# A change to a kernel

A Trainium2 kernel in raw Bass. Each change is traced through the code before it is run; then its result is given, and at the end why.

## The inputs

From the reference program:

~~~python
kernel_name = 'mk_xattn_ffn_d2_seqx_r8_7f0c51'
~~~

The reference program's inputs, by name, type and shape:

~~~text
x: float32 [32, 128, 128]
ctx_1024: float32 [32, 77, 128]
mask_1x1xSxS2_ik0: int32 [1, 1, 128, 77]
L0_xattn_wq: float32 [1024, 128]
L0_xattn_wk: float32 [256, 128]
L0_xattn_wv: float32 [256, 128]
L0_xattn_wo: float32 [128, 1024]
L0_xattn_q_norm_w: float32 [64]
L0_xattn_k_norm_w: float32 [64]
L0_ffn_wg: float32 [8, 128]
L0_ffn_w1: float32 [8, 256, 128]
L0_ffn_w3: float32 [8, 256, 128]
L0_ffn_w2: float32 [8, 128, 256]
L1_xattn_w_q: float32 [128, 128]
L1_xattn_w_k: float32 [128, 128]
L1_xattn_w_v: float32 [128, 128]
L1_xattn_w_o: float32 [128, 128]
L1_ffn_wqkv: float32 [2, 128, 1536]
L1_ffn_q_scale: float32 [2, 64]
L1_ffn_k_scale: float32 [2, 64]
L1_ffn_wo: float32 [2, 512, 128]
L1_ffn_ln_g: float32 [2, 128]
L1_ffn_ln_b: float32 [2, 128]
L1_ffn_w1: float32 [2, 128, 682]
L1_ffn_b1: float32 [2, 682]
L1_ffn_w2: float32 [2, 341, 128]
L1_ffn_b2: float32 [2, 128]
~~~

## The kernel

This version passes the check below. Parts that the changes do not touch are left out, as marked.

~~~python
from contextlib import ExitStack
import numpy as np
import concourse.bass as bass
from concourse import mybir
F32 = mybir.dt.float32
F32R = mybir.dt.float32r
BF16 = mybir.dt.bfloat16
I32 = mybir.dt.int32
U32 = mybir.dt.uint32
ALU = mybir.AluOpType
ACT = mybir.ActivationFunctionType
AX = mybir.AxisListType
NB = 32
T = 128
D = 128
SK = 77
# ... lines 17 to 20 left out
DEPTH, HL, DL = 2, 8, 64
WINDOW = 64
# ... lines 23 to 26 left out
ST = 8
# ... lines 28 to 38 left out
class It:
# ... lines 40 to 42 left out
    def b(self, lag):
        if self.static and not 0 <= self.i - lag < self.n:
            return None
        return self.i - lag
    def m(self, lag, size):
        return (self.phase - lag) % size
    def seen(self, lag):
        return not self.static or self.i >= lag
    def upto(self, lag, base=0):
        last = min(self.i - lag, self.n - 1) if self.static else self.i - lag
        return last + base + 1
# ... lines 54 to 72 left out
def past(b):
    return type(b) is not int or b >= 0
def nth(n, j, k):
    return (n - 1) * k + j
def count(b, j=1, k=1, base=0):
    return (b + base) * k + j
def program(nc, out, x_in, ctx_in, mask_in, wq0_in, wkv0_in, wo0_in, nrm0_in, wg_in, w1e_in, w3e_in, w2e_in,
            l1_in, wqkv_in, qks_in, wol_in, lng_in, w1l_in, b1l_in, w2l_in,
            ident_in, band_in, rot_in, keyi_in, head_in):
    with ExitStack() as ctx:
# ... lines 83 to 86 left out
        def at(name, shape, dt=F32):
            size = 2 if dt == BF16 else 4
            for n in shape[1:]:
                size *= n
            t = nc.alloc_sbuf_tensor_at(name, shape, dt, offset=room[0])
            room[0] += (size + 31) // 32 * 32
            assert room[0] <= nc.sbuf_usable_end, name
            return t
        R = [ctx.enter_context(nc.psum_tensor(f"slot{i}", [128, 2, 512], F32)) for i in range(4)]
        def bank(k):
            return R[k // 2][:, k % 2, :]
        X = at("X", [128, NB, D])
# ... lines 99 to 167 left out
        st = at("st", [128, ST, 6])
# ... lines 169 to 190 left out
        H2 = at("H2", [128, NB, D])
# ... lines 192 to 204 left out
        a["sqk"] = at("a_sqk", [128, 256])
        a["kr"] = at("a_kr", [128, 256])
# ... lines 207 to 210 left out
        a["rq"] = at("a_rq", [128, 2, 16])
        a["rk"] = at("a_rk", [128, 4])
        a["kn"] = at("a_kn", [128, 4, 2, 64])
        a["v"] = at("a_vt", [128, 4, 256])
        a["kb"] = at("a_kb", [128, 2, 4, 2 * SK])
# ... lines 216 to 222 stand in the diff
        a["rc"] = at("a_rc", [128, 16])
        a["pT"] = at("a_pT", [128, 16, 128])
# ... lines 225 to 284 left out
        def S(name):
            if name not in made:
                made[name] = sem(name)
            return made[name]
        def load(e):
# ... lines 290 to 295 left out
            e.dma_start(X[:, 0:NB // 2, :], x_in[:, 0:half].rearrange("p (b d) -> p b d", d=D)).then_inc(S("x0_in"), 16)
# ... lines 297 to 312 left out
        def split_act(e):
# ... lines 314 to 318 left out
            for k in range(4):
                e.activation(bandb[:, k, :], band[:], ACT.Copy).then_inc(S("high"), 1)
# ... lines 321 to 324 left out
        def split_expert_act(e, n):
            e.wait_ge(S(f"stage{n}_in"), 32)
            e.activation(half_of_experts(w13[0], n), staged_experts(n), ACT.Copy).then_inc(S("high"), 1)
# ... lines 328 to 331 left out
        def split_dve(e):
# ... lines 333 to 338 left out
            e.memset(a["kb"][:], 0.0).then_inc(S("const"), 1)
# ... lines 340 to 346 left out
            e.tensor_tensor(a["wqk"][:], nrm0[:, 0:1], nrm0[:, 1:2], ALU.mult).then_inc(S("const"), 1)
# ... lines 348 to 351 left out
        def first_stats(e, n):
            b = n * ST
            e.wait_ge(S(f"x{2 * b // NB}_in"), 16)
            for u in range(ST):
                e.bn_stats(st[:, u, :], X[:, b + u, :]).then_inc(S("stat0"), 1)
            for u in range(ST):
                e.wait_ge(S("stat0"), b + u + 1)
                e.bn_aggr(agg[:, u, :], st[:, u, :]).then_inc(S("stat"), 1)
# ... lines 360 to 376 left out
        def rows(ap, b):
            return ap[:, bass.ds(b, 1), :]
        def apart(e):
            e.sem_inc(S("apart"), 1)
# ... lines 381 to 386 left out
        def a_tensor(e):
# ... lines 388 to 390 left out
            def router(it):
                b5, b6 = it.b(5), it.b(6)
# ... lines 393 to 399 stand in the diff
                    e.wait_ge(S("r_v"), count(b6, 4, 4))
                    e.wait_ge(S("r_M"), count(b6))
                    e.wait_ge(S("r_Ms"), count(b6))
                    e.matmul(R[0][:, 0, 160:192], upper[:], r_["M"][:].rearrange("p a b -> p (a b)"), start=True, stop=False)
                    for j in range(GB):
                        for k in range(j):
                            e.matmul(R[0][:, 0, 160 + NE * j:168 + NE * j], onesb[:], r_["M"][:, k, :], start=False, stop=False)
                        mm = e.matmul(R[0][:, 0, 160 + NE * j:168 + NE * j], onesb[:], r_["Ms"][:, half_of(it, 6), :],
                                      start=False, stop=(j == GB - 1))
                    mm.then_inc(S("r_pf"), 4)
                if b5 is not None:
                    e.wait_ge(S("r_v"), count(b5, 1, 4))
                    e.transpose(R[0][:, 0, 0:128], r_["xn"][:, it.m(5, 8), :], ident[:]).then_inc(S("r_p"), 1)
            def logits(it):
                b = it.b(5)
                if b is not None:
                    e.wait_ge(S("r_v"), count(b, 2, 4))
                    e.matmul(R[0][:, 0, 128:128 + NE], r_["xT"][:], wg[:], start=True, stop=True).then_inc(S("r_p"), 1)
            def turned(it, half):
                b, slot = it.b(3), (2, 3)[half]
                if half == 0:
                    if it.seen(3):
                        e.wait_ge(S("ac_expa"), it.upto(3))
                else:
                    if it.seen(3):
                        e.wait_ge(S("ac_expb"), it.upto(3))
                e.wait_ge(S(("ac_na", "ac_nb")[half]), count(b))
                for c in range(8):
# ... lines 428 to 434 stand in the diff
                        e.wait_ge(S("ac_v"), it.upto(1))
                    if it.static:
                        if it.seen(2):
                            e.wait_ge(S("a_qTe"), it.upto(2))
                        if it.seen(4):
                            e.wait_ge(S("ac_oTe"), it.upto(4))
# ... lines 441 to 457 stand in the diff
                    if routed and it.b(5) is not None:
                        e.wait_ge(S("r_v"), count(it.b(5), 4, 4))
# ... lines 460 to 465 left out
            def body(it):
                b = it.b(2)
                if b is not None:
                    if it.seen(4):
                        e.wait_ge(S("ac_oTe"), it.upto(4))
# ... lines 471 to 477 stand in the diff
                    mm.then_inc(S("a_qT"), 1)
                b = it.b(1)
                if b is not None:
                    p = it.m(1, 2)
                    if it.seen(5):
# ... lines 483 to 513 stand in the diff
                                e.wait_ge(S("ac_pTa"), it.upto(3))
# ... lines 515 to 541 stand in the diff
                    mm.then_inc(S("a_pj"), 1)
                output(it)
# ... lines 544 to 576 left out
        def a_scalar(e):
            def body(it):
                b = it.b(2)
                if b is not None:
                    e.wait_ge(S("a_qT"), count(b))
                    e.activation(a["qT"][:].rearrange("p (a c) t -> p a (c t)", a=2), R[1][:], ACT.Copy).then_inc(S("a_qTe"), 1)
                b = it.b(1)
                if b is not None:
                    e.wait_ge(S("a_pj"), count(b, 1, 3))
# ... lines 586 to 591 stand in the diff
                    e.activation(a["pT"][0:SK, 0:8, :].rearrange("p (a c) t -> p a (c t)", a=2), R[2][0:SK, :, :], ACT.Copy)\
# ... lines 593 to 601 stand in the diff
                        e.wait_ge(S("a_qT"), count(b - 1))
                    e.activation(a["q"][:].rearrange("p (a b) -> p a b", a=2), R[0][:], ACT.Copy).then_inc(S("a_ev"), 1)
                b = it.b(2)
                if b is not None:
                    e.wait_ge(S("a_nma"), count(b))
                    exponentials(e, a, 2, 0, 4, SK, S("ac_expa"), a["rq"][:, it.m(2, 2), :])
                if it.static and it.i == NB + 2:
                    e.activation(g_["s"][:, 0, 0:2], eps[:, 0, :], ACT.Silu)
                b = it.b(3)
                if b is not None:
# ... lines 612 to 617 stand in the diff
                    exponentials(e, a, 3, 1, 4, SK, S("ac_expb"), a["rq"][:, it.m(2, 2), :])
                if it.static and 2 <= it.i <= 3:
# ... lines 620 to 630 left out
        def exponentials(e, t, slot, half, nbank, nk, done, scale=None, head=lambda h: h):
            for k in range(2 * nbank):
                h = 2 * nbank * half + k
                i = e.activation(t["p"][:, h, :], R[slot][:, k // nbank, nk * (k % nbank):nk * (k % nbank) + nk], ACT.Exp,
                                 bias=t["nm"][:, h:h + 1], scale=1.0 if scale is None else scale[:, head(h):head(h) + 1])
            i.then_inc(done, 1)
        def normalize(e, t, h, nk):
            p = t["p"][:, h, :]
            return e.tensor_tensor(p, p, t["rc"][:, h].unsqueeze(2).to_broadcast([128, h.stop - h.start, nk]), ALU.mult)
        def layernorm(e, src, dst, b, m):
            return e.tensor_scalar(dst[:, m:m + 1, :], rows(src, b), mv[:, bass.ds(b, 1), 0:1].rearrange("p a b -> p (a b)"),
                                   rs[:, bass.ds(b, 1)], ALU.subtract, ALU.mult)
        def a_vector(e):
            e.wait_ge(S("rs"), 1)
            def largest(b, it, half, slot):
# ... lines 646 to 655 stand in the diff
            def chosen(b):
                e.wait_ge(S("r_v"), count(b, 4, 4))
                e.tensor_copy(r_["id"][:, bass.ds(b - 3, GB), :], r_["ix"][:, :, 0:2]).then_inc(S("r_g"), 4)
                e.tensor_tensor(r_["dl"][:, bass.ds(b - 3, GB)], r_["mx"][:, :, 1], r_["mx"][:, :, 0], ALU.subtract)\
# ... lines 660 to 666 left out
            def places(b, h, p):
# ... lines 668 to 670 left out
                e.tensor_reduce(r_["red"][:], r_["M"][:].rearrange("p a b -> p b a"), AX.X, ALU.add).then_inc(S("r_g"), 4)
# ... lines 672 to 678 left out
                e.tensor_reduce(r_["pr"][:, bass.ds(b - 3, GB), :], r_["t"][:], AX.X, ALU.add).then_inc(S("r_g"), 16)
                e.wait_ge(S("r_g"), after_group(b, 8))
                e.tensor_copy(r_["ps"][:, p, :, :], r_["pr"][:, bass.ds(b - 3, GB), :]).then_inc(S("r_at"), 4)
            def tables(h):
# ... lines 683 to 688 left out
                e.tensor_reduce(w["nt"][:], w["gt"][:], AX.X, ALU.add).then_inc(S("h_"), 1)
                e.wait_ge(S("h_"), 9 * h + 1)
                e.tensor_tensor(w["cm"][:], order[:], w["nt"][:].unsqueeze(1).to_broadcast([128, NE, NE]), ALU.mult).then_inc(S("h_"), 1)
                e.wait_ge(S("h_"), 9 * h + 2)
                e.tensor_reduce(w["cu"][:], w["cm"][:], AX.X, ALU.add).then_inc(S("h_"), 1)
# ... lines 694 to 697 left out
                e.tensor_reduce(w["et"][:], w["ge"][:], AX.X, ALU.add).then_inc(S("h_"), 1)
            def tables_rest(h):
                w = h_
                n = slice(NT * h, NT * h + NT)
                e.tensor_tensor(w["gn"][:], w["ge"][:], w["nt"][:].unsqueeze(1).to_broadcast([128, NT, NE]), ALU.mult).then_inc(S("h_"), 1)
                e.wait_ge(S("h_"), 9 * h + 6)
                e.tensor_reduce(w["st"][:], w["gn"][:], AX.X, ALU.add).then_inc(S("h_"), 1)
                e.tensor_scalar(table["expert"][:, n], w["et"][:], float(NE - 1), None, ALU.min).then_inc(S("r_tab"), 1)
                e.wait_ge(S("h_"), 9 * h + 7)
                e.tensor_tensor(w["of"][:], tile[:], w["st"][:], ALU.subtract).then_inc(S("h_"), 1)
                e.wait_ge(S("h_"), 9 * h + 8)
                e.tensor_scalar(w["of"][:], w["of"][:], 128.0, None, ALU.mult).then_inc(S("h_"), 1)
# ... lines 710 to 718 left out
            def answers(h):
# ... lines 720 to 729 left out
                e.tensor_reduce(w["sh"][:], w["eq"][:], AX.X, ALU.add).then_inc(S("r_w"), 1)
# ... lines 731 to 733 left out
            def sums(b, half):
                h = slice(8 * half, 8 * half + 8)
                e.wait_ge(S(("ac_expa", "ac_expb")[half]), count(b))
                e.tensor_reduce(a["sum"][:, h], a["p"][:, h, :], AX.X, ALU.add).then_inc(S("a_sum"), 1)
                e.wait_ge(S("a_sum"), count(b, 1 + 2 * half, 4))
                e.reciprocal(a["rc"][:, h], a["sum"][:, h]).then_inc(S("a_sum"), 1)
            def row_normed(it):
                b5 = it.b(5)
                if b5 is not None:
                    e.wait_ge(S("ac_rs"), count(b5))
                    if past(b5 - 8):
                        e.wait_ge(S(f"r_sc{it.m(5, 8)}"), 4 * (b5 - it.m(5, 8)))
                    apart(e)
                    layernorm(e, X, r_["xn"], b5, it.m(5, 8)).then_inc(S("r_v"), 1)
            def row_turned(it):
                b5 = it.b(5)
                if b5 is not None:
                    e.wait_ge(S("r_p"), count(b5, 1, 2))
                    e.tensor_copy(r_["xT"][:], R[0][:, 0, 0:128]).then_inc(S("r_v"), 1)
            def row_chosen(it):
                b5, m = it.b(5), it.m(5, 4)
                if b5 is not None:
                    e.wait_ge(S("r_p"), count(b5, 2, 2))
                    apart(e)
                    e.max(r_["mx"][:, m, :], R[0][:, 0, 128:128 + NE]).then_inc(S("r_v"), 1)
                    e.wait_ge(S("r_v"), count(b5, 3, 4))
                    apart(e)
                    e.max_index(r_["ix"][:, m, :], r_["mx"][:, m, :], R[0][:, 0, 128:128 + NE]).then_inc(S("r_v"), 1)
# ... lines 762 to 769 left out
            def second_half(it):
                b = it.b(3)
                if b is not None:
                    e.wait_ge(S("ac_PTb"), count(b))
                    e.tensor_copy(a["pT"][0:SK, 8:16, :].rearrange("p (a c) t -> p a (c t)", a=2), R[3][0:SK, :, :])\
                        .then_inc(S("ac_pTb"), 1)
            def added(it):
                b = it.b(4)
                if b is not None:
                    e.wait_ge(S("ac_wo"), count(b))
                    e.tensor_tensor(rows(X, b), rows(X, b), R[0][:, 0:1, 0:128], ALU.add).then_inc(S("ac_add"), 1)
            def measured(it):
                b = it.b(4)
                if b is not None:
                    e.wait_ge(S("ac_add"), count(b))
                    apart(e)
                    e.bn_stats(st[:, 0, :], rows(X, b)).then_inc(S("ac_bn"), 1)
                    stats_tail(e, b, S("ac_bn"), S("ac_ag"), S("ac_ve"))
            def body(it):
# ... lines 789 to 809 stand in the diff
                group_placed(it)
                group_chosen(it)
                b = it.b(2)
                if b is not None:
                    largest(b, it, 1, 3)
                b = it.b(1)
                if b is not None:
                    e.wait_ge(S("a_var"), count(b, 3, 4))
                    if past(b - 1):
                        e.wait_ge(S("a_rq"), count(b - 1))
                    e.tensor_scalar(a["vvq"][:], a["ssq"][:], 1.0 / DH0, RMS_EPS, ALU.mult, ALU.add)\
                        .then_inc(S("a_var"), 1)
# ... lines 822 to 824 left out
                b = it.b(0)
                if b is not None:
                    e.wait_ge(S("ac_xTp"), count(b))
                    if it.b(1) is not None:
                        e.wait_ge(S("a_pj"), count(it.b(1), 3, 3))
                    e.tensor_copy(a["xT"][0][:, it.m(0, 2), :], R[0][:, 1, 384:512]).then_inc(S("ac_xh"), 1)
                    e.wait_ge(S("ac_xh"), count(b))
                    e.tensor_tensor(a["xT"][1][:, it.m(0, 2), :], R[0][:, 1, 384:512],
                                    a["xT"][0][:, it.m(0, 2), :].bitcast(F32), ALU.subtract).then_inc(S("ac_xl"), 1)
# ... lines 834 to 850 stand in the diff
                        split_expert_dve(e, it.i - 2)
                    if it.i < NB // ST - 1:
# ... lines 853 to 858 left out
            def shares():
# ... lines 860 to 864 left out
                e.tensor_tensor(r_["w"][:, 1, :], r_["dn"][:], r_["w"][:, 0, :], ALU.mult).then_inc(S("r_w"), 1)
# ... lines 866 to 896 left out
        def stats_tail(e, b, bn, ag, vs, k=1, j=0, base=0):
            e.wait_ge(bn, count(b, j + 1, k, base))
            apart(e)
            e.bn_aggr(agg[:, 0, :], st[:, 0, :]).then_inc(ag, 1)
            e.wait_ge(ag, count(b, j + 1, k, base))
            e.tensor_tensor(rows(mv, b), agg[:, 0:1, :], eps[:, 0:1, :], ALU.add).then_inc(vs, 1)
        def root(e, b):
            apart(e)
            return e.tensor_tensor(rs[:, bass.ds(b, 1)], mv[:, bass.ds(b, 1), 1:2].rearrange("p a b -> p (a b)"),
                                   nhalf[:, 0:1], ALU.pow)
# ... lines 907 to 910 left out
        def scatter(e, it):
            b = it.b(10)
            if b is not None:
                j = it.m(10, GB)
                e.wait_ge(S("r_at"), b + (GB - j))
                apart(e)
                for k in range(2):
                    e.indirect_dma_start(xs[half_of(it, 10)][:, :],
                                         bass.IndirectOffsetOnAxis(ap=r_["ps"][:, it.m(10, 8) // GB, j, k:k + 1], axis=0),
                                         r_["xn"][:, it.m(10, 8), :], None).then_inc(S(f"r_sc{it.m(10, 8)}"), 16)
        def a_pool(e):
            e.wait_ge(S("ctx_in"), 16)
# ... lines 923 to 962 stand in the diff
                if h == 0:
                    e.wait_ge(S("cleared1"), 16)
            pipeline(e, NB, 16, 8, body, [A_PART], cleared)
        def split_context(e, t, it, b):
            m = it.m(0, 4)
            if past(it.i - 4):
                e.wait_ge(S("a_pj"), count(it.i - 4, 2, 3))
            e.tensor_copy(t["c"][0][:, m:m + 1, :], rows(ctx_sb, b)).then_inc(S("ac_ch"), 1)
            e.wait_ge(S("ac_ch"), count(b))
            apart(e)
            e.tensor_tensor(t["c"][1][:, m:m + 1, :], rows(ctx_sb, b), t["c"][0][:, m:m + 1, :].bitcast(F32),
                            ALU.subtract).then_inc(S("ac_cl"), 1)
        LAST = SEG * NT - 1
        def first_batch(it, lag, upto=0):
            return it.static and 0 <= it.i - lag <= upto
        def tile_bank(it):
            return bank(1) if it.static else bank(it.m(0, 2))
        def b_tensor(e):
            t = g_
            expert_of = [e.alloc_register(f"expert_of{j}") for j in range(8)]
            def body(it):
                b = it.b(0)
                if b is not None:
                    m = it.m(0, 4)
# ... lines 987 to 992 stand in the diff
                    else:
                        e.wait_ge(S("b_xl"), count(b - 2))
# ... lines 995 to 997 left out
                if b is not None:
# ... lines 999 to 1002 left out
                    if past(b - 2):
# ... lines 1004 to 1034 left out
        def b_scalar(e):
            t = g_
            def body(it):
                b = it.b(0)
                if b is not None:
# ... lines 1040 to 1043 left out
                    e.activation(t["xT"][0][:, q, :], tile_bank(it)[:, 0:128], ACT.Copy).then_inc(S("b_xh"), 1)
# ... lines 1045 to 1050 left out
                if b is not None:
# ... lines 1052 to 1055 left out
                    e.activation(t["gT"][:, q, :, :].rearrange("p a b -> p (a b)"), bank(4 + q)[:, 0:256], ACT.Copy).then_inc(S("b_gT"), 1)
# ... lines 1057 to 1081 left out
        def b_sync(e):
# ... lines 1083 to 1106 left out
            def between(part):
                if part == 0:
                    routed(1)
# ... lines 1110 to 1236 left out
        def c_vector(e):
            t = c_
            e.wait_ge(S("r_w"), 11)
            def largest(b, half, slot):
                s = R[slot][:, :, 0:4 * SK].rearrange("p a (j k) -> p a j k", k=SK)
                e.wait_ge(S(("ac_Sa", "ac_Sb")[half]), count(b, base=NB))
                e.tensor_reduce(t["nm"][:, 8 * half:8 * half + 8], s, AX.X, ALU.max, negate=True)\
                    .then_inc(S(("ac_mxa", "ac_mxb")[half]), 1)
# ... lines 1245 to 1279 left out
                    e.tensor_tensor(t["kb"][0][:, it.m(3, 2), :, :], t["kh"][:].bitcast(F32).unsqueeze(1).to_broadcast([128, 4, SK]),
                                    blocks, ALU.mult)
                    e.wait_ge(S("c_sp"), count(b, 2, 3))
                    e.tensor_tensor(t["kb"][1][:, it.m(3, 2), :, :], t["kl"][:].unsqueeze(1).to_broadcast([128, 4, SK]),
                                    blocks, ALU.mult).then_inc(S("c_sp"), 1)
# ... lines 1285 to 1311 left out
        def c_pool(e):
# ... lines 1313 to 1320 left out
            def second_half(part):
                if part == 0:
                    for m in range(2):
                        e.wait_ge(S(f"b_out{m}"), 16 * SEG * NT // 4)
# ... lines 1325 to 1378 left out
        def da_tensor(e, l):
            t, B = d, NB * l
            def body(it):
# ... lines 1382 to 1385 left out
                if b is not None:
                    if it.seen(5):
                        e.wait_ge(S("d_exp"), it.upto(5, B))
# ... lines 1389 to 1394 left out
                if b is not None:
                    if it.seen(6):
                        e.wait_ge(S("d_div"), nth(it.upto(6, B), 2, 2))
# ... lines 1398 to 1402 left out
                if b is not None:
# ... lines 1404 to 1407 left out
                    if it.seen(7):
                        e.wait_ge(S("d_add"), it.upto(7, B))
# ... lines 1410 to 1412 left out
                if b is not None:
# ... lines 1414 to 1416 left out
                    for h in range(HL):
                        o = DL * (h % 2)
                        mm = e.matmul(R[2][:, h % 2, 128 * (h // 2):128 * (h // 2) + 128], t["qT"][o:o + DL, h // 2, :],
                                      t["qT"][o:o + DL, 4 + h // 2, :], start=False, stop=(h >= HL - 2))
                    mm.then_inc(S("d_S"), 1)
                b = it.b(6)
                if b is not None:
                    if it.seen(7):
                        e.wait_ge(S("d_add"), it.upto(7, B))
                    if it.seen(1):
                        e.wait_ge(S("d_hl"), it.upto(1, B))
                    e.wait_ge(S("d_div"), count(b, 2, 2, base=B))
# ... lines 1429 to 1434 stand in the diff
                    if first_batch(it, 2):
                        slot_free(e, l, 0)
                    elif past(b - 1):
# ... lines 1438 to 1444 left out
                    elif not first_batch(it, 2):
                        e.wait_ge(S("d_v"), count(b - 1, base=B))
# ... lines 1447 to 1459 stand in the diff
                    for c in range(4):
                        mm = e.matmul(R[1][:, 1, 0:128], t["oT"][:, c, :], wol[:, l, c, :], start=(c == 0), stop=(c == 3))
                    mm.then_inc(S("d_wo"), 1)
            return body
        def da_scalar(e, l):
            t, B = d, NB * l
            def body(it):
                b = it.b(4)
                if b is not None:
                    e.wait_ge(S("d_qkTp"), count(b, base=B))
                    e.activation(t["qT"][:].rearrange("p (a c) t -> p a (c t)", a=2), R[2][:], ACT.Copy).then_inc(S("d_qkT"), 1)
                b = it.b(1)
                if b is not None:
                    e.wait_ge(S("d_zT"), count(b, base=B))
                    e.activation(t["hT"][0][:, it.m(1, 2), :], z_bank(it), ACT.Copy).then_inc(S("d_hh"), 1)
                b = it.b(5)
                if b is not None:
                    e.wait_ge(S("d_PT"), count(b, base=B))
                    e.activation(t["pT"][:].rearrange("p (a c) t -> p a (c t)", a=2), R[3][:], ACT.Copy).then_inc(S("d_pT"), 1)
                b = it.b(6)
                if b is not None:
                    e.wait_ge(S("d_OT"), count(b, base=B))
                    e.activation(t["oT"][:].rearrange("p c t -> p (c t)"), R[1][:, 1, :], ACT.Copy).then_inc(S("d_oTe"), 1)
# ... lines 1483 to 1488 left out
                if b is not None:
# ... lines 1490 to 1494 left out
                    e.activation(t["sq"][:].rearrange("p (a b) -> p a b", a=2), qk_slot(it, 1)[:], ACT.Square).then_inc(S("d_sq"), 1)
                    e.wait_ge(S("d_vp"), count(b, base=B))
                    if past(b - 4):
                        e.wait_ge(S("d_PV"), count(b - 4, base=B))
# ... lines 1499 to 1501 left out
        def da_vector(e, l):
            t, B = d, NB * l
            def body(it):
# ... lines 1505 to 1520 left out
                if b is not None and l == 0:
                    if first_batch(it, 0):
                        e.wait_ge(S("ac_ch"), count(NB - 1, base=NB))
                    if it.static:
                        e.wait_ge(S("ac_rs"), count(b if b < 7 else NB - 1, base=NB))
                    e.tensor_scalar(rows(Z, b), rows(X, b), mv[:, bass.ds(b, 1), 0:1].rearrange("p a b -> p (a b)"),
                                    rs[:, bass.ds(b, 1)], ALU.subtract, ALU.mult).then_inc(S("d_zn"), 1)
# ... lines 1528 to 1536 left out
                if b is not None:
                    e.wait_ge(S("d_S"), count(b, base=B))
                    if it.seen(2):
                        e.wait_ge(S("d_v"), it.upto(2, B))
                    e.tensor_reduce(R[1][:, 0, 0:8], R[2][:].rearrange("p a (j k) -> p a j k", k=128), AX.X, ALU.max, negate=True)\
                        .then_inc(S("d_max"), 1)
                    e.wait_ge(S("d_max"), count(b, 1, 2, base=B))
                    e.tensor_tensor(t["nm"][:].rearrange("p (a j) -> p a j", a=2), R[1][:, 0, 0:8].rearrange("p (a j) -> p a j", a=2),
                                    t["r"][:, it.m(4, 4), 0:8].rearrange("p (j a) -> p a j", a=2), ALU.mult).then_inc(S("d_max"), 1)
                b = it.b(2)
                if b is not None:
                    e.tensor_reduce(t["ss"][:, p, :], t["sq"][:].rearrange("p (h d) -> p h d", d=DL), AX.X, ALU.add)\
                        .then_inc(S("d_rot"), 1)
                    e.wait_ge(S("d_rot"), count(b, 2, 3, base=B))
# ... lines 1551 to 1563 stand in the diff
                    rc = t["rc"][:].rearrange("p (a j) -> p a j", a=2)
                    e.wait_ge(S("d_PV"), count(b, base=B))
                    e.reciprocal(rc, o[:, :, :, 64]).then_inc(S("d_div"), 1)
# ... lines 1567 to 1572 stand in the diff
                    e.tensor_tensor(rows(Z, b), rows(Z, b), R[1][:, 1:2, 0:128], ALU.add).then_inc(S("d_add"), 1)
            return body
        def da_pool(e, l):
            t, B = d, NB * l
            def body(it):
                b = it.b(2)
                if b is not None:
# ... lines 1580 to 1583 left out
                    if past(b - 4):
# ... lines 1585 to 1591 left out
                if b is not None:
                    e.wait_ge(S("ac_ve"), count(b, base=B + 2 * NB))
                    root(e, b).then_inc(S("ac_rs"), 1)
            return body
        def da_sync(e, l):
# ... lines 1597 to 1599 left out
            def body(it):
# ... lines 1601 to 1603 left out
                if b is not None:
# ... lines 1605 to 1608 left out
                    if it.seen(4):
                        e.wait_ge(S("d_zT"), it.upto(4, B))
# ... lines 1611 to 1614 left out
                if b is not None:
                    s = S(f"d_h2_{it.m(6, 4)}")
                    e.wait_ge(S("d_add"), count(b, base=B))
                    e.dma_start(H2[:, bass.ds(b, 1), 0:64], Z[:, bass.ds(b, 1), 0:64]).then_inc(s, 16)
                    e.dma_start(H2[1:128, bass.ds(b, 1), 64:128], Z[0:127, bass.ds(b, 1), 64:128]).then_inc(s, 16)
# ... lines 1620 to 1822 left out
        def _(pool):
            start_pool(pool)
            a_pool(pool)
            steps_of_c, halves, second_half = c_pool(pool)
# ... lines 1827 to 1859 left out
        for half in range(2):
# ... lines 1861 to 1866 left out
def constants():
# ... lines 1868 to 1871 left out
    half = np.arange(0, DL, 2, dtype=np.float32)
    freqs = (t.astype(np.float32)[:, None] * (1.0 / np.float32(10000.0) ** (half / DL)).astype(np.float32)[None]).astype(np.float64)
    base = (half + 0.4 * DL) / (1.4 * DL)
    scale = base[None, :].astype(np.float64) ** ((t - T // 2) / float(WINDOW // 2))[:, None]
    cos, sin = np.cos(freqs), np.sin(freqs)
    both = lambda x, y: np.concatenate([x, y], axis=-1)
# ... lines 1878 to 1897 left out
~~~

## The check

Each version is built for the chip and then run in the instruction-level simulator with its race detector on. The run must end, and the outputs must be finite and agree with the reference within bounds. A version can fail by a data race, a semaphore race, a deadlock, NaN or inf, wrong values, a read of memory that it has not written, or a refusal by the build. The simulator fills memory that was never written with NaN and refuses most reads of bytes that still belong to an earlier tile. The race detector takes semaphore waits and drains, with what follows from them, as order. Queue order serves between TensorE's matmuls and transposes, except in the row-tile case below; on another engine it does not order a compute instruction's write after an earlier compute instruction's read, whatever the distance. It also counts as data races, when nothing orders them, two engines on one PSUM bank and 32-partition quadrant, reads included; two matmuls from different row tiles of one tiling mode into one bank and quadrant; and two Pool instructions in which different Q7 cores both read or both write the same 16 partitions, the cores being counted from each operand's start partition. A wait on an engine's compute instruction covers its earlier compute instructions. Most reads of SBUF or PSUM bytes last written under another tensor's name are refused, padding included.

## Change 1, to the kernel above

~~~diff
--- before.py
+++ after.py
@@ -216,7 +216,6 @@
         a["wqk"] = at("a_wqk", [128, 1])
         a["q"] = at("a_q", [128, 1024])
         a["qT"] = at("a_qT", [128, 8, 128])
-        a["mx"] = at("a_mx", [128, 16])
         a["nm"] = at("a_nm", [128, 16])
         a["p"] = at("a_p", [128, 16, SK])
         a["sum"] = at("a_sum", [128, 16])
@@ -393,7 +392,7 @@
                 if b5 is None and b6 is None:
                     return
                 if it.seen(1):
-                    e.wait_ge(S("a_ev"), nth(it.upto(1), 3, 3))
+                    e.wait_ge(S("a_ev"), nth(it.upto(1), 4, 4))
                 if it.static:
                     e.wait_ge(S("ac_add"), it.upto(5))
                 if b6 is not None and it.m(6, GB) == 3:
@@ -428,7 +427,7 @@
                     h = 8 * half + 4 * (c // 4) + 2 * (c % 2) + c // 2 % 2
                     mm = e.transpose(R[slot][0:SK, c // 4, 128 * (c % 4):128 * (c % 4) + 128], a["p"][:, h, :], ident[:])
                 mm.then_inc(S(("ac_PTa", "ac_PTb")[half]), 1)
-            def values(it):
+            def values(it, between=None):
                 b = it.b(3)
                 if b is not None:
                     if it.seen(1):
@@ -441,17 +440,21 @@
                     e.wait_ge(S("ac_pTa"), count(b))
                     e.wait_ge(S("ac_pTb"), count(b))
                     for g in range(HK0):
+                        if g == 2 and between is not None:
+                            between()
                         for odd in range(2):
                             mm = e.matmul(R[1][64 * odd:64 * odd + 64, g // 2, 256 * (g % 2):256 * (g % 2) + 256],
                                           a["v"][0:SK, it.m(3, 4), DH0 * g:DH0 * g + DH0],
                                           a["pT"][0:SK, 4 * g + 2 * odd:4 * g + 2 * odd + 2, :].rearrange("p a b -> p (a b)"),
                                           start=True, stop=True)
                     mm.then_inc(S("ac_PV"), 1)
+                elif between is not None:
+                    between()
             def output(it, routed=True):
                 b = it.b(4)
                 if b is not None:
                     if it.seen(1):
-                        e.wait_ge(S("a_ev"), nth(it.upto(1), 3, 3))
+                        e.wait_ge(S("a_ev"), nth(it.upto(1), 4, 4))
                     if it.static:
                         if it.seen(5):
                             e.wait_ge(S("ac_add"), it.upto(5))
@@ -471,7 +474,7 @@
                     if it.static:
                         if it.seen(2):
                             e.wait_ge(S("ac_v"), it.upto(2))
-                    e.wait_ge(S("a_ev"), count(b, 3, 3))
+                    e.wait_ge(S("a_ev"), count(b, 4, 4))
                     for c in range(8):
                         mm = e.transpose(R[1][:, c // 4, 128 * (c % 4):128 * (c % 4) + 128],
                                          a["q"][:, 128 * c:128 * c + 128], ident[:])
@@ -483,31 +486,31 @@
                         e.wait_ge(S("ac_add"), it.upto(5))
                     if it.static:
                         if it.seen(2):
-                            e.wait_ge(S("a_ev"), nth(it.upto(2), 3, 3))
+                            e.wait_ge(S("a_ev"), nth(it.upto(2), 4, 4))
                     if it.seen(1):
                         e.wait_ge(S("ac_xl"), it.upto(1))
                     if it.seen(2):
                         e.wait_ge(S("a_kTe"), it.upto(2))
+                        e.wait_ge(S("a_kTo"), it.upto(2))
                     e.wait_ge(S("ac_xl"), count(b))
                     for h in range(2):
                         mm = passes(e, R[0][:, h, :], [x[:, p, :] for x in a["xT"]],
                                     [w[:, 512 * h:512 * h + 512] for w in wq0])
                     mm.then_inc(S("a_pj"), 1)
-                b = it.b(3)
-                if b is not None:
-                    for half in range(2):
-                        turned(it, half)
-                b = it.b(1)
-                if b is not None:
                     if it.seen(2):
                         e.wait_ge(S("a_qTe"), it.upto(2))
                     e.wait_ge(S("ac_cl"), count(b))
                     passes(e, R[1][0:SK, 0, :], [c[:, it.m(1, 4), :] for c in a["c"]], [w[:] for w in wkv0])\
                         .then_inc(S("a_pj"), 1)
+                b = it.b(3)
+                if b is not None:
+                    for half in range(2):
+                        turned(it, half)
                 b = it.b(2)
                 if b is not None:
                     e.wait_ge(S("a_qTe"), count(b))
                     e.wait_ge(S("a_kTe"), count(b))
+                    e.wait_ge(S("a_kTo"), count(b))
                     for half, slot in ((0, 2), (1, 3)):
                         if half == 0:
                             if it.seen(3):
@@ -515,27 +518,23 @@
                         else:
                             if it.seen(3):
                                 e.wait_ge(S("ac_pTb"), it.upto(3))
-                        if half == 1:
-                            router(it)
                         for k in range(4):
                             c = 4 * half + k
                             mm = e.matmul(R[slot][:, k // 2, 2 * SK * (k % 2):2 * SK * (k % 2) + 2 * SK],
                                           a["qT"][:, c, :], a["kb"][:, it.m(2, 2), c // 2, :], start=True, stop=True)
                         mm.then_inc(S(("ac_Sa", "ac_Sb")[half]), 1)
-                else:
-                    router(it)
-                logits(it)
-                values(it)
+                router(it)
+                values(it, lambda: logits(it))
                 if it.b(0) is not None or it.b(1) is not None:
                     if it.seen(1):
-                        e.wait_ge(S("a_ev"), nth(it.upto(1), 3, 3))
+                        e.wait_ge(S("a_ev"), nth(it.upto(1), 4, 4))
                 b = it.b(0)
                 if b is not None:
                     e.wait_ge(S("ac_xn"), count(b))
                     e.transpose(R[0][:, 1, 384:512], a["xn"][:, it.m(0, 2), :], ident[:]).then_inc(S("ac_xTp"), 1)
                 b = it.b(1)
                 if b is not None:
-                    e.wait_ge(S("a_k"), count(b, 3, 3))
+                    e.wait_ge(S("a_k"), count(b, 2, 2))
                     for c in range(4):
                         mm = e.transpose(R[0][:, 1, SK * c:SK * c + SK],
                                          a["kn"][0:SK, c, :, :].rearrange("p a b -> p (a b)"), ident[0:SK, 0:SK])
@@ -586,6 +585,12 @@
                     if past(b - 1):
                         e.wait_ge(S("a_var"), count(b - 1, 3, 4))
                     e.activation(a["sq"][:].rearrange("p (a b) -> p a b", a=2), R[0][:], ACT.Square).then_inc(S("a_ev"), 1)
+                b = it.b(1)
+                if b is not None:
+                    e.wait_ge(S("a_pj"), count(b, 2, 3))
+                    if past(b - 1):
+                        e.wait_ge(S("a_var"), count(b - 1, 1, 4))
+                    e.activation(a["sqk"][0:SK, :], R[1][0:SK, 0, 0:256], ACT.Square).then_inc(S("a_ev"), 1)
                 b = it.b(3)
                 if b is not None:
                     e.wait_ge(S("ac_PTa"), count(b))
@@ -593,9 +598,8 @@
                         .then_inc(S("ac_pTa"), 1)
                 b = it.b(1)
                 if b is not None:
-                    e.wait_ge(S("a_pj"), count(b, 2, 3))
                     if past(b - 1):
-                        e.wait_ge(S("a_k"), count(b - 1, 3, 3))
+                        e.wait_ge(S("a_k"), count(b - 1, 2, 2))
                     e.activation(a["kr"][0:SK, :], R[1][0:SK, 0, 0:256], ACT.Copy).then_inc(S("a_ev"), 1)
                     e.activation(a["v"][0:SK, it.m(1, 4), :], R[1][0:SK, 0, 256:512], ACT.Copy).then_inc(S("ac_v"), 1)
                     if past(b - 1):
@@ -612,6 +616,11 @@
                     e.wait_ge(S("ac_PV"), count(b))
                     e.activation(a["oT"][:, it.m(3, 2), :, :].rearrange("p (a c) t -> p a (c t)", a=2), R[1][:], ACT.Copy)\
                         .then_inc(S("ac_oTe"), 1)
+                b = it.b(1)
+                if b is not None:
+                    e.wait_ge(S("a_pj"), count(b, 3, 3))
+                    e.activation(a["kb"][64:128, it.m(1, 2), :, SK:2 * SK], R[0][64:128, 1, 0:4 * SK].rearrange("p (g k) -> p g k", k=SK),
+                                 ACT.Copy, scale=a["wqk"][64:128, 0:1]).then_inc(S("a_kTo"), 1)
                 b = it.b(2)
                 if b is not None:
                     e.wait_ge(S("a_nmb"), count(b))
@@ -646,10 +655,11 @@
                 s = R[slot][:, :, 0:4 * SK].rearrange("p a (j k) -> p a j k", k=SK)
                 h = slice(8 * half, 8 * half + 8)
                 e.wait_ge(S(("ac_Sa", "ac_Sb")[half]), count(b))
-                e.tensor_reduce(a["mx"][:, h], s, AX.X, ALU.max, negate=True).then_inc(S(("ac_mxa", "ac_mxb")[half]), 1)
+                mx = R[slot][:, 0, 4 * SK:4 * SK + 8]
+                e.tensor_reduce(mx, s, AX.X, ALU.max, negate=True).then_inc(S(("ac_mxa", "ac_mxb")[half]), 1)
                 e.wait_ge(S("a_rq"), count(b))
                 e.wait_ge(S(("ac_mxa", "ac_mxb")[half]), count(b))
-                e.tensor_tensor(a["nm"][:, h], a["mx"][:, h], a["rq"][:, it.m(2, 2), h], ALU.mult)\
+                e.tensor_tensor(a["nm"][:, h], mx, a["rq"][:, it.m(2, 2), h], ALU.mult)\
                     .then_inc(S(("a_nma", "a_nmb")[half]), 1)
             def after_group(b, n):
                 return (b - 3) * 8 + 4 * n
@@ -789,21 +799,23 @@
                 b = it.b(0)
                 if b is not None:
                     layernorm(e, X, a["xn"], b, it.m(0, 2)).then_inc(S("ac_xn"), 1)
-                second_half(it)
-                row_normed(it)
-                b = it.b(2)
-                if b is not None:
-                    largest(b, it, 0, 2)
-                row_turned(it)
-                b = it.b(1)
-                if b is not None:
-                    e.wait_ge(S("a_k"), count(b, 1, 3))
+                b = it.b(1)
+                if b is not None:
+                    e.wait_ge(S("a_ev"), count(b, 2, 4))
                     e.tensor_reduce(a["ssk"][0:SK, :], a["sqk"][0:SK, :].rearrange("p (h d) -> p h d", d=DH0),
                                     AX.X, ALU.add).then_inc(S("a_var"), 1)
                     e.wait_ge(S("a_var"), count(b, 1, 4))
                     e.tensor_scalar(a["vvk"][0:SK, :], a["ssk"][0:SK, :], 1.0 / DH0, RMS_EPS, ALU.mult, ALU.add)\
                         .then_inc(S("a_var"), 1)
-                    e.wait_ge(S("a_ev"), count(b, 1, 3))
+                row_normed(it)
+                second_half(it)
+                b = it.b(2)
+                if b is not None:
+                    largest(b, it, 0, 2)
+                row_turned(it)
+                b = it.b(1)
+                if b is not None:
+                    e.wait_ge(S("a_ev"), count(b, 1, 4))
                     e.tensor_reduce(a["ssq"][:], a["sq"][:].rearrange("p (h d) -> p h d", d=DH0), AX.X, ALU.add)\
                         .then_inc(S("a_var"), 1)
                 row_chosen(it)
@@ -834,17 +846,12 @@
                 b = it.b(1)
                 if b is not None:
                     e.wait_ge(S("a_pj"), count(b, 3, 3))
-                    for odd in range(2):
-                        o = slice(64 * odd, 64 * odd + 64)
-                        i = e.tensor_scalar(a["kb"][o, it.m(1, 2), :, SK * odd:SK * odd + SK],
-                                            R[0][o, 1, 0:4 * SK].rearrange("p (g k) -> p g k", k=SK), a["wqk"][o, 0:1], None, ALU.mult)
-                    i.then_inc(S("a_kTe"), 1)
+                    e.tensor_scalar(a["kb"][0:64, it.m(1, 2), :, 0:SK], R[0][0:64, 1, 0:4 * SK].rearrange("p (g k) -> p g k", k=SK),
+                                    a["wqk"][0:64, 0:1], None, ALU.mult).then_inc(S("a_kTe"), 1)
                 added(it)
                 b = it.b(2)
                 if b is not None:
                     sums(b, 1)
-                    e.wait_ge(S("a_sum"), count(b, 4, 4))
-                    normalize(e, a, slice(8, 16), SK).then_inc(S("ac_nb"), 1)
                 measured(it)
                 if it.static and it.i < NB // ST:
                     if it.i >= 2:
@@ -923,40 +930,40 @@
             def body(it):
                 if it.static and it.i == 7:
                     e.wait_ge(S("cleared0"), 16)
-                b = it.b(0)
-                if b is not None:
-                    split_context(e, a, it, b)
-                b = it.b(1)
-                if b is not None:
-                    e.wait_ge(S("a_ev"), count(b, 2, 3))
-                    if past(b - 1):
-                        e.wait_ge(S("a_var"), count(b - 1, 1, 4))
-                    e.tensor_tensor(a["sqk"][0:SK, :], a["kr"][0:SK, :], a["kr"][0:SK, :], ALU.mult).then_inc(S("a_k"), 1)
-                scatter(e, it)
+                b = it.b(1)
                 if b is not None:
                     e.wait_ge(S("a_var"), count(b, 2, 4))
                     e.tensor_tensor(a["rk"][0:SK, :], a["vvk"][0:SK, :], nhalf[0:SK, 0:4], ALU.pow).then_inc(S("a_k"), 1)
-                    e.wait_ge(S("a_k"), count(b, 2, 3))
+                    e.wait_ge(S("a_ev"), count(b, 3, 4))
+                    e.wait_ge(S("a_k"), count(b, 1, 2))
                     if past(b - 1):
                         e.wait_ge(S("a_pj"), count(b - 1, 3, 3))
                     e.tensor_tensor(a["kn"][0:SK, :, :, :],
                                     a["kr"][0:SK, :].rearrange("p (h d) -> p h d", d=DH0).unsqueeze(2).to_broadcast([SK, 4, 2, DH0]),
                                     a["rk"][0:SK, :].unsqueeze(2).unsqueeze(3).to_broadcast([SK, 4, 2, DH0]),
                                     ALU.mult).then_inc(S("a_k"), 1)
+                b = it.b(0)
+                if b is not None:
+                    split_context(e, a, it, b)
+                scatter(e, it)
                 b = it.b(2)
                 if b is not None:
                     e.wait_ge(S("a_sum"), count(b, 2, 4))
                     normalize(e, a, slice(0, 8), SK).then_inc(S("ac_na"), 1)
+                b = it.b(2)
+                if b is not None:
+                    e.wait_ge(S("a_sum"), count(b, 4, 4))
+                    normalize(e, a, slice(8, 16), SK).then_inc(S("ac_nb"), 1)
+                b = it.b(4)
+                if b is not None:
+                    e.wait_ge(S("ac_ve"), count(b))
+                    root(e, b).then_inc(S("ac_rs"), 1)
                 b = it.b(1)
                 if b is not None:
                     e.wait_ge(S("a_var"), count(b, 4, 4))
                     if past(b - 2):
                         e.wait_ge(S("ac_expb"), count(b - 2))
                     e.tensor_tensor(a["rq"][:, it.m(1, 2), :], a["vvq"][:], nhalf[:, 0:16], ALU.pow).then_inc(S("a_rq"), 1)
-                b = it.b(4)
-                if b is not None:
-                    e.wait_ge(S("ac_ve"), count(b))
-                    root(e, b).then_inc(S("ac_rs"), 1)
                 if it.static and it.i < NB // ST - 1:
                     first_roots(e, it.i + 1)
             def cleared(h):
@@ -987,6 +994,7 @@
                     if first_batch(it, 0):
                         e.wait_ge(S("ac_xl"), count(NB - 1))
                         e.wait_ge(S("a_kTe"), count(NB - 1))
+                        e.wait_ge(S("a_kTo"), count(NB - 1))
                         e.wait_ge(S("split"), 4)
                     elif it.static:
                         e.wait_ge(S("b_xl"), count(b - 1))
@@ -1429,6 +1437,13 @@
                     for c in range(4):
                         mm = e.transpose(R[1][:, 1, 128 * c:128 * c + 128], t["on"][:, it.m(6, 2), 128 * c:128 * c + 128], ident[:])
                     mm.then_inc(S("d_OT"), 1)
+                b = it.b(5)
+                if b is not None:
+                    e.wait_ge(S("d_pT"), count(b, base=B))
+                    for h in range(HL):
+                        mm = e.matmul(R[3][:, h // 4, 65 * (h % 4):65 * (h % 4) + 65], t["pT"][:, 4 * (h % 2) + h // 2, :],
+                                      t["v1"][:, it.m(5, 4), h, :], start=True, stop=True)
+                    mm.then_inc(S("d_PV"), 1)
                 b = it.b(1)
                 if b is not None:
                     x = [x[:, it.m(1, 2), :] for x in t["hT"]]
@@ -1447,13 +1462,6 @@
                     if it.seen(4):
                         e.wait_ge(S("d_max"), nth(it.upto(4, B), 2, 2))
                     passes(e, v_bank(it), x, [w[:, 1024:1536] for w in wqkv[l]]).then_inc(S("d_vp"), 1)
-                b = it.b(5)
-                if b is not None:
-                    e.wait_ge(S("d_pT"), count(b, base=B))
-                    for h in range(HL):
-                        mm = e.matmul(R[3][:, h // 4, 65 * (h % 4):65 * (h % 4) + 65], t["pT"][:, 4 * (h % 2) + h // 2, :],
-                                      t["v1"][:, it.m(5, 4), h, :], start=True, stop=True)
-                    mm.then_inc(S("d_PV"), 1)
                 b = it.b(6)
                 if b is not None:
                     e.wait_ge(S("d_oTe"), count(b, base=B))
@@ -1551,13 +1559,6 @@
                     if past(it.i - 4):
                         e.wait_ge(S("d_key"), count(it.i - 4, 2, 3, base=B))
                     e.tensor_scalar(t["vv"][:, p, :], t["ss"][:, p, :], 1e-24, None, ALU.max).then_inc(S("d_rot"), 1)
-                b = it.b(7)
-                if b is not None:
-                    m = it.m(7, 4)
-                    e.wait_ge(S(f"d_h2_{m}"), 8 * (b + B) + 32 - 8 * m)
-                    apart(e)
-                    e.bn_stats(st[:, 0, :], rows(H2, b)).then_inc(S("ac_bn"), 1)
-                    stats_tail(e, b, S("ac_bn"), S("ac_ag"), S("ac_ve"), base=B + 2 * NB)
                 b = it.b(5)
                 if b is not None:
                     o = R[3][:, :, 0:260].rearrange("p a (j k) -> p a j k", k=65)
@@ -1567,6 +1568,13 @@
                     e.wait_ge(S("d_div"), count(b, 1, 2, base=B))
                     e.tensor_tensor(t["on"][:, it.m(5, 2), :].rearrange("p (a j k) -> p a j k", a=2, j=4), o[:, :, :, 0:64],
                                     rc.unsqueeze(3).to_broadcast([128, 2, 4, 64]), ALU.mult).then_inc(S("d_div"), 1)
+                b = it.b(7)
+                if b is not None:
+                    m = it.m(7, 4)
+                    e.wait_ge(S(f"d_h2_{m}"), 8 * (b + B) + 32 - 8 * m)
+                    apart(e)
+                    e.bn_stats(st[:, 0, :], rows(H2, b)).then_inc(S("ac_bn"), 1)
+                    stats_tail(e, b, S("ac_bn"), S("ac_ag"), S("ac_ve"), base=B + 2 * NB)
                 b = it.b(6)
                 if b is not None:
                     e.wait_ge(S("d_wo"), count(b, base=B))
~~~

### Trace

**Step 1. The hunks.**
- `a["mx"]` is dropped.
- `router`, `output`: `a_ev` becomes four per batch.
- `values`: a `between` callback before g == 2.
- `body` of `a_tensor`: `a_ev` 4, new `a_kTo` waits, K/V projection into `R[1][0:SK, 0, :]` before `turned`, `router` after both score halves, `logits` inside `values`, `a_k` two per batch.
- `a_scalar`: a Square of K into `sqk`; the odd half of `kb` written from `R[0][64:128, 1, 0:308]`, incrementing `a_kTo`.
- `largest`: `mx` lives at `R[slot][:, 0, 308:316]`.
- `a_vector`: `ssk` early, `second_half` after `row_normed`, even half of `kb` only, second normalize removed.
- `a_pool`: `sqk` product gone, both normalizes here, `root` before `rq`.
- `b_tensor`: an `a_kTo` wait.
- `da_tensor`, `da_vector`: the PV block and the H2 statistics move.

**Step 2. Do the counts agree?** ScalarE increments `a_ev` per batch as sq 1, sqk 2, kr 3, q 4. Readers use `count(b, 1, 4)` for `ssq`, `count(b, 2, 4)` for `ssk`, `count(b, 3, 4)` for `kn` and `count(b, 4, 4)` for the q transposes. For b = 0 these are 1, 2, 3, 4; for b = 31 they are 125 to 128. `nth(n, 4, 4)` is 4n, the last increment of batch n-1. `a_k` has rk 1 and kn 2, matching `count(b, 1, 2)` and `count(b, 2, 2)`. The counts agree.

**Step 3. `sqk` and `kr` overwritten too soon?** The Square waits `a_var` at `count(b - 1, 1, 4)`, the `ssk` reduction that read `sqk`. The `kr` copy waits `a_k` at `count(b - 1, 2, 2)`, the `kn` product. Both earlier readers are covered.

**Step 4. `mx` in PSUM.** Scores fill 0:308 of each bank of the slot, so columns 308:316 are free, and eight fp32 words stay inside 512. The write is fp32. `tensor_tensor` has one PSUM input, `mx`, with `rq` in SBUF, which satisfies VectorE's limit of one PSUM tensor input in the Trainium skill's PSUM page. ScalarE's exponentials on that bank wait `a_nma` or `a_nmb`, incremented by the last VectorE access. TensorE's next write into the slot in `turned` waits `ac_expa` or `ac_expb`. No open pair on slots 2 and 3.

**Step 5. Do the moves lock the engines?** In trip i, Pool's `kn` needs `a_var` 2 and `a_ev` 3. VectorE reaches `ssk` right after `xn`. ScalarE's sqk needs `a_pj` 2, which TensorE now issues before `turned`. `logits` needs `row_turned`, which follows `largest(b, it, 0, 2)` and needs only `ac_Sa`, already issued. `row_chosen` gets its logits before g == 2. `kTo` needs `a_pj` 3, which rests on `kn`; Pool issues `kn` before its normalizes. `exp b` follows `kTo` and feeds `sums(b, 1)`, then Pool's second normalize, then `turned` in the next trip. `rq` of b(1) is needed one trip later. No cycle appears in the printed lines.

**Step 6. Is bank 0 of `R[0]` still safe?** `router` writes after `a_ev` 4n, past the copy of q. Its transpose is read after `r_p`; `logits` waits `r_v` 2, and `output` waits `r_v` 4 where routed. PV writes `R[1]` instead, so the callback does not share its bank.

**Step 7. The new ScalarE read of `R[0]` bank 1.** It is:
`e.wait_ge(S("a_pj"), count(b, 3, 3))`, then `e.activation(a["kb"][64:128, ...], R[0][64:128, 1, 0:4 * SK]..., scale=a["wqk"][64:128, 0:1])`.
VectorE's even half reads `R[0][0:64, 1, ...]`, quadrants 0 and 1, while ScalarE reads quadrants 2 and 3, so that pair is disjoint.

Which other access touches quadrants 2 and 3 of this bank? VectorE's b(0) block:
`e.wait_ge(S("a_pj"), count(it.b(1), 3, 3))`, then `e.tensor_copy(a["xT"][0][...], R[0][:, 1, 384:512])`, then a subtract reading the same columns. These span 128 partitions. Columns 384:512 and 0:308 are different bytes but one 2 KiB bank. The PSUM page states that two engines reading one bank and quadrant collide even on disjoint columns, and the check counts reads.

**Step 8. Does a wait order the pair?** Trip 1: b(0) = 1, b(1) = 0. VectorE waits `ac_xTp` ≥ 2 and `a_pj` ≥ 3; ScalarE waits `a_pj` ≥ 3. Both released by the same TensorE increment.
- ScalarE first? VectorE would have to wait on `kTo` or a later ScalarE increment. The name `a_kTo` is new, and its only waits are in `a_tensor` and `b_tensor`, so unprinted unchanged lines cannot hold one. `ac_expb` follows `kTo`, but `sums(b, 1)` comes after the xT copy. `ac_expa` precedes `kTo`.
- VectorE first? `kTo` would need `ac_xh`, `ac_xl` or a later VectorE increment. Earlier ScalarE waits in the trip are `a_qT`, `a_pj`, `a_var` and `a_k` of b-1, `ac_PTa`, `a_nma` and `ac_PV`; none reaches this trip's xT copy. TensorE waits `ac_xl` at `upto(1)`, the previous trip's value, so the chain through TensorE does not close it either.

Middle trip i = 10: batch 9's `kTo` meets batch 10's xT copy with the same waits, `a_pj` ≥ 30 on both. Last such trip i = 31: batch 30 against 31, `a_pj` ≥ 93. The pair stays open throughout. Previously VectorE did both reads itself.

**Step 9. Remaining places.** ScalarE's first `kb` write follows VectorE's memset: `a_pj` 3 rests on `kn`, which waits `a_var`, incremented after that memset. The d block PV waits `d_pT`; the SBUF reader of `on` still waits `d_div`. `b_tensor` waits `a_kTo` at `count(NB - 1)` before reusing the banks. The H2 statistics keep their own waits.

**Step 10. Weighing.** The counts, `mx` placement and moved blocks hold. The xT reads on VectorE and the odd-half read on ScalarE share `R[0]` bank 1, quadrants 2 and 3, with no order between them, from trip 1. The race detector should report this PSUM bank conflict first; no earlier fault shows in the printed lines.

Verdict before the run: it fails with a data race (chance of passing: 4 in 100).

### Result

The version failed with a data race.

~~~text
PsumBankConflict: PSUM bank conflict (core 0): Activation READ(slot0) and the earlier DVE READ(slot0) both use PSUM bank 1, partitions 64-95, and nothing orders them: the earlier instruction is DVE instruction #58 and engine Activation is only synchronized with DVE instructions through #55.
Prior Instruction I-3784 : DVE TensorCopy wait:S[a_pj]>=3 out=[dt.float32r@a_xTh_144_set+128:[[256, 128], [1, 128]]] in=[dt.float32@slot0_set+896:[[1024, 128], [1, 128]]]  update:S[ac_xh]++1
Current Instruction I-1104 : ACT Activation wait:S[a_pj]>=3 out=[dt.float32@a_kb_159_set+78925:[[1232, 64], [154, 4], [1, 77]]] in=[dt.float32@slot0_set+66048:[[1024, 64], [1, 308]], 0, dt.float32@a_wqk_160_set+64:[[1, 64], [1, 1]], 0] func=ActivationFunctionType.Copy  update:S[a_kTo]++1
~~~

## Trying a fix

Steps 7 and 8 found this fault. The message's DVE TensorCopy `ac_xh` (#58) and ACT Activation `a_kTo` both wait `a_pj>=3` and read slot0 bank 1, partitions 64-95 here. The b(0) block must wait for `a_kTo`; TensorE's wait on `ac_xl` already orders the next trip's ScalarE read.

~~~diff
--- before.py
+++ after.py
@@ -839,5 +839,5 @@
                     e.wait_ge(S("ac_xTp"), count(b))
                     if it.b(1) is not None:
-                        e.wait_ge(S("a_pj"), count(it.b(1), 3, 3))
+                        e.wait_ge(S("a_kTo"), count(it.b(1)))
                     e.tensor_copy(a["xT"][0][:, it.m(0, 2), :], R[0][:, 1, 384:512]).then_inc(S("ac_xh"), 1)
                     e.wait_ge(S("ac_xh"), count(b))
~~~

Both xT reads now follow the odd-half read, and `a_kTo` itself implies `a_pj` 3. The new risk is deadlock: ScalarE passes `a_nma` and `ac_PV` first, but `largest` on slot 2 precedes this block, and `ac_xTp` already required the PV matmuls to be issued. `expb` comes after `kTo`. The even half stays in quadrants 0 and 1. A second fault in the moved d blocks or left-out lines remains possible. Chance of passing: 86 in 100.

The patched version passed the check.

The pass confirms that the new wait orders the pair and locks nothing, in the moved blocks and left-out lines too; the patched version was not run on a chip. It cures the fault. It gives up overlap: both xT reads, and the even half of `kb` queued behind them, now follow the odd-half read. A wait for `ac_xl` before ScalarE's activation is another place, untested, that would leave the two halves unordered.

## Why change 1 failed

The deciding rule is in the check and in the Trainium skill's PSUM page: two engines must not use one bank and quadrant at once, disjoint columns and two reads included. Before the change VectorE's queue held both `kb` reads and the xT reads.

On a chip an overlap does harm: the page reports `PSUM_COLLISION` and mostly wrong data for colliding reads. Whether these two would overlap there was not run.

The trace in hindsight. The forecast was right, and by the true cause: step 7 found the shared bank and quadrants, and step 8 decided it by searching both directions for an order. Its wait values hold when recounted. One remark in step 5 is too strong: `largest(b, it, 0, 2)` does not need only `ac_Sa`, since its product also waits `a_rq`, and `row_turned` itself waits `r_p`. Pool issues that `rq` one trip earlier and `router` precedes `logits`, so the conclusion of step 5 is unchanged. The first result settles that no unprinted wait orders the pair. The patched version keeps the `mx` placement, the four-step `a_ev` count and the engine order, so steps 2, 4 and 5 gain a simulator pass only. The memset remark in step 9 rested partly on left-out lines.

To carry over. When part of a PSUM read moves to another engine, list every access of the other engines, the old one first, to that bank and quadrant, reads of other columns included, and find a wait on one engine that rests on the other engine's increment; a shared wait on TensorE does not order the two readers.
